# A change to a kernel

A Trainium2 kernel in raw Bass. Each change is traced through the code before it is run; then its result is given, and at the end why.

## The inputs

From the reference program:

~~~python
kernel_name = 'mk_prb_d1_jaxref_r8_9a3f7e'
_drawn_inputs = setup_inputs
def setup_inputs(seed: int=0):
    np.random.seed(seed)
    _w = jnp.asarray
    def _L0_attn_setup():
        import jax, jax.numpy as jnp
        import numpy as np
        B, S, E, H = (4, 256, 128, 16)
        D = E // H
        def _split_heads(x):
            b, s, _ = x.shape
            return x.reshape(b, s, H, D).transpose(0, 2, 1, 3)
        key = jax.random.key(seed)
        ks = jax.random.split(key, 6)
        scale = 1.0 / np.sqrt(E)
        return {'inputs': jax.random.normal(ks[0], (B, S, E), dtype=jnp.float32), 'Wq': jax.random.normal(ks[1], (E, E), dtype=jnp.float32) * scale, 'bq': jnp.zeros((E,), dtype=jnp.float32), 'Wk': jax.random.normal(ks[2], (E, E), dtype=jnp.float32) * scale, 'bk': jnp.zeros((E,), dtype=jnp.float32), 'Wv': jax.random.normal(ks[3], (E, E), dtype=jnp.float32) * scale, 'bv': jnp.zeros((E,), dtype=jnp.float32), 'Wo': jax.random.normal(ks[4], (E, E), dtype=jnp.float32) * scale, 'bo': jnp.zeros((E,), dtype=jnp.float32)}
    _L0_attn_in = _L0_attn_setup()
    def _L0_ffn_setup():
        import jax, jax.numpy as jnp
        import numpy as np
        TOP_K = 2
        key = jax.random.key(seed)
        k0, k1, k2, k3, k4 = jax.random.split(key, 5)
        B, S, D, H, E = (4, 256, 128, 256, 8)
        x = jax.random.normal(k0, (B, S, D), dtype=jnp.float32)
        router_w = jax.random.normal(k1, (E, D), dtype=jnp.float32) * D ** (-0.5)
        w_gate = jax.random.normal(k2, (E, D, H), dtype=jnp.float32) * D ** (-0.5)
        w_up = jax.random.normal(k3, (E, D, H), dtype=jnp.float32) * D ** (-0.5)
        w_down = jax.random.normal(k4, (E, H, D), dtype=jnp.float32) * H ** (-0.5)
        return {'x': x, 'router_w': router_w, 'w_gate': w_gate, 'w_up': w_up, 'w_down': w_down}
    _L0_ffn_in = _L0_ffn_setup()
    _d = {'L0_attn_inputs': _L0_attn_in['inputs'], 'L0_attn_Wq': _L0_attn_in['Wq'], 'L0_attn_bq': _L0_attn_in['bq'], 'L0_attn_Wk': _L0_attn_in['Wk'], 'L0_attn_bk': _L0_attn_in['bk'], 'L0_attn_Wv': _L0_attn_in['Wv'], 'L0_attn_bv': _L0_attn_in['bv'], 'L0_attn_Wo': _L0_attn_in['Wo'], 'L0_attn_bo': _L0_attn_in['bo'], 'L0_ffn_router_w': _L0_ffn_in['router_w'], 'L0_ffn_w_gate': _L0_ffn_in['w_gate'], 'L0_ffn_w_up': _L0_ffn_in['w_up'], 'L0_ffn_w_down': _L0_ffn_in['w_down']}
    _x0 = _d['L0_attn_inputs']
    _d['L0_attn_inputs'] = jax.random.normal(jax.random.fold_in(jax.random.key(seed), 1), (4, 1024, 128), dtype=_x0.dtype)
    del _x0
    return _d
def setup_inputs(seed=0):
    import zlib
    import numpy as np
    out = dict(_drawn_inputs(seed))
    spreads = {'L0_attn_bq': (0.0, 0.8),
     'L0_attn_bk': (0.0, 0.8),
     'L0_attn_bv': (0.0, 0.1),
     'L0_attn_bo': (0.0, 0.1)}
    factors = {}
    for name, (base, spread) in spreads.items():
        noise = np.random.default_rng([zlib.crc32(name.encode()), seed]).standard_normal(out[name].shape)
        drawn = base * np.exp(spread * noise) if base else spread * noise
        out[name] = jnp.asarray(drawn.astype(out[name].dtype))
    for name, factor in factors.items():
        out[name] = (out[name] * factor).astype(out[name].dtype)
    return out
~~~

## The kernel

This version passes the check below. Parts that the changes do not touch are left out, as marked.

~~~python
from contextlib import ExitStack
import numpy as np
import concourse.bass as bass
from concourse import mybir
F32 = mybir.dt.float32
F32R = mybir.dt.float32r
I32 = mybir.dt.int32
U32 = mybir.dt.uint32
BF16 = mybir.dt.bfloat16
ALU = mybir.AluOpType
ACT = mybir.ActivationFunctionType
AX = mybir.AxisListType
P = 128
B, S, E = 4, 1024, 128
H = 16
D = E // H
NE = 8
F = 256
T = B * S
NT = T // P
CH = 512
NC = T // CH
TPC = CH // P
KT = S // P
NP = B * H // 2
PPB = H // 2
# ... lines 27 to 37 stand in the diff
WARM = 24
# ... lines 39 to 65 stand in the diff
    for _job, _slot in (("turn", 2 * (_c - 3)), ("lg", 2 * (_c - 3) + 1), ("q", 3 * (_c - 2)), ("k", 3 * (_c - 2) + 1), ("v", 3 * (_c - 2) + 2)):
        CHUNK_AT.setdefault((_slot // 2 - LX, 2 * (_slot % 2)), []).append((_job, _c))
FILL_AT = [(_slot // 2 - LX, 2 * (_slot % 2)) for _slot in (1, 18, 19, 20, 21)]
UPPER_AT = {u: c for (u, n), jobs in CHUNK_AT.items() for job, c in jobs if job == "k"}
LOGITS_AT = NC - 4 - LX
ROUTE_AT = {r - 5: r for r in range(12)}
SUM_AT = {U - 4 + b: b for b in range(B)}
# ... lines 73 to 85 stand in the diff
        for order in (opened, filled, read):
            order.append(job)
    for job in (("turn", 0), ("turn", 1), ("q", 0), ("k", 0), ("v", 0), ("q", 1), ("k", 1), ("v", 1)):
        plain(job)
    for u in UNITS:
        taken = 0
        for n, (kind, a, b) in enumerate(items_of(u)):
            for job in CHUNK_AT.get((u, n), ()):
                if job[0] != "lg":
                    plain(job)
            if kind == "score":
                plain(("score", u, a, b))
# ... lines 98 to 108 stand in the diff
        if u in OT_AT:
            x_no["out", OT_AT[u]] = len(x_no)
        if u == RANKS_AT:
            x_no["ranks",] = len(x_no)
        if u == IDX_AT:
            x_no["idx",] = len(x_no)
# ... lines 115 to 119 left out
    read_no = {job: n for n, job in enumerate(read)}
    last = {bank: (bank - 4, None) for bank in range(4)}
    bank_of, freed_by = {}, {}
    for job in opened:
# ... lines 124 to 128 left out
        last[bank_of[job]] = (read_no[job], job)
    return {job: n for n, job in enumerate(filled)}, read_no, bank_of, freed_by, x_no
FILL_NO, READ_NO, BANK_OF, FREED_BY, X_NO = numbers()
def build(nc, x, Wq, bq, Wk, bk, Wv, bv, Wo, bo, router_w, w_gate, w_up, w_down, out):
    ctx = ExitStack()
    with ctx:
        ctx.enter_context(nc.allow_non_contiguous_dma(reason="bias columns"))
        def sb(name, shape, dt=F32):
            return ctx.enter_context(nc.sbuf_tensor(name, shape, dt))
        def sem(name):
            return ctx.enter_context(nc.semaphore(name))
        def sems(name, n=2):
            return [sem(f"{name}{k}") for k in range(n)]
        def dram(name, shape, dt):
# ... lines 143 to 149 stand in the diff
        qk = [sb(f"qk{s}", [P, 2, S], F32R) for s in range(NQ)]
        probs = sb("probs", [P, NPB, 2, 2, CH])
        stage = sb("stage", [P, 3, 2, 2, CH])
        qk_st, hi_st, lo_st = (stage[:, k] for k in range(3))
        in_tiles = (stage[:, :, :, :, :].rearrange("p k s z t -> p (k s z t)").bitcast(BF16)[:, 0:2 * NT * 2 * TILES]
                    .rearrange("p (k n w t) -> p k n w t", k=2, n=NT, w=2))
        gu_w = sb("gu_w", [P, 2, 2, F])
        dn_w = sb("dn_w", [P, 2, F // P, E])
        attn = sb("attn", [P, 2, 2, TPC, E])
        y_acc = sb("y_acc", [P, NT, E])
        early = y_acc[:, :, :].rearrange("p n e -> p (n e)")
        gt = early[:, 0:4 * NT * NE].rearrange("p (k n e) -> p k n e", k=4, e=NE)
# ... lines 162 to 169 stand in the diff
        row_f = sb("row_f", [P, 1])
        row_b = sb("row_b", [P, 1], BF16)
        idx = sb("idx", [P, TILES], U32)
        tile_of = sb("tile_of", [P, 2, NT], BF16)
        place_of = sb("place_of", [P, 2, NT], BF16)
        attn_T = sb("attn_T", [P, 2 * TPC, P])
        o_sb = sb("o_sb", [P, 2, CH])
        recip = sb("recip", [P, 2, TPC, 4])
        maxima = sb("maxima", [P, 2, KT, 2, 2])
# ... lines 179 to 186 stand in the diff
        th = sb("th", [P, 2, F])
        gxu = sb("gxu", [P, F])
        hid = sb("hid", [P, 2, F])
        result = sb("result", [P, 3, E])
        xnT = sb("xnT", [P, NC, CH])
        at_places = (xnT[:, :, :].rearrange("p c t -> p (c t)").bitcast(BF16).rearrange("p (k n r) -> p k n r", k=2, n=NT))
        wq, wk, wo = (sb(n, [P, E]) for n in ("wq", "wk", "wo"))
        wv = sb("wv", [P, E])
        rw_cols = sb("rw_cols", [P, NE])
        bcol = sb("bcol", [P, 4])
        bv_bc = sb("bv_bc", [P, P])
        bo_row = sb("bo_row", [P, E])
        rw_in = sb("rw_in", [NE, E])
        ident = sb("ident", [P, P])
        rank = sb("rank", [P, NE])
        before = sb("before", [P, P], BF16)
# ... lines 203 to 211 left out
        tile_f = sb("tile_f", [P, TILES])
# ... lines 213 to 215 left out
        ps = ctx.enter_context(nc.psum_tensor("ps", [P, 8, CH], F32))
# ... lines 217 to 227 left out
        xn_ready, xn_rest, lg_ps, iota_ready, acc_set, added = (sem(n) for n in ("xn_ready", "xn_rest", "lg_ps", "iota_ready", "acc_set", "added"))
# ... lines 229 to 232 left out
        rows_stored, acc_in, sum_step = sem("rows_stored"), sems("acc_in", B), sem("sum_step")
        slots_known, match_step, tiles_ready, places_ready, idx_step, idx_ready = (sem(n) for n in (
            "slots_known", "match_step", "tiles_ready", "places_ready", "idx_step", "idx_ready"))
        qk_in, s_filled, s_read, x_filled, x_read = sems("qk_in", NQ), sem("s_filled"), sem("s_read"), sem("x_filled"), sem("x_read")
        pv_done, o_out, recip_ready = sem("pv_done"), sem("o_out"), sem("recip_ready")
        m_step, m_split, m_in = sem("m_step"), sem("m_split"), sems("m_in")
        gu_in, dn_in, xg_in = sems("gu_in"), sems("dn_in"), sems("xg_in", 4)
        gate_step, gate_ready, hid_step, hid_ready = (sem(n) for n in ("gate_step", "gate_ready", "hid_step", "hid_ready"))
        y_ready, last_ready, y_out, half_done = sem("y_ready"), sem("last_ready"), sem("y_out"), sem("half_done")
        def s_full(*job):
            return FILL_NO[job] + 1
        def s_taken(*job):
            return READ_NO[job] + 1
# ... lines 246 to 249 left out
        def first_of(kind, u):
            return next(i for i in items_of(u) if i[0] == kind)[1:]
        def x_full(*job):
            return X_NO[job] + 1
        block = ctx.enter_context(nc.Block())
        @block.sync
        def _(sp):
            def load_x(b):
                n = NT // B
                sp.dma_start(x_sb[:, b * n:(b + 1) * n, 0:E], x_t[:, b * n:(b + 1) * n, :]).then_inc(x_in[b], 16)
            load_x(0)
            sp.dma_start(wq[:, :], Wq).then_inc(proj_in, 16)
            sp.dma_start(wk[:, :], Wk).then_inc(proj_in, 16)
            sp.dma_start(wv[:, :], Wv).then_inc(proj_in, 16)
            for b in range(1, B):
                load_x(b)
            def store_parts(c):
                s, t = c % 2, slice(c * CH, (c + 1) * CH)
                sp.wait_ge(hi_ready, 2 * c + 1)
                sp.dma_start(q_dram[:, 0, :, t], hi_st[:, s, 0, :]).then_inc(parts_stored[c], 16)
                sp.wait_ge(hi_ready, 2 * c + 2)
                for k in (0, 2) if c != 1 else (0,):
                    sp.dma_start(k_dram[:, k, :, t], hi_st[:, s, 1, :]).then_inc(parts_stored[c], 16)
                sp.wait_ge(lo_ready, 2 * c + 1)
                sp.dma_start(q_dram[:, 1, :, t], lo_st[:, s, 0, :]).then_inc(parts_stored[c], 16)
                sp.wait_ge(lo_ready, 2 * c + 2)
                sp.dma_start(k_dram[:, 1, :, t], lo_st[:, s, 1, :]).then_inc(parts_stored[c], 16)
            def load_pair(p):
                s, b, h0 = p % NQ, p // PPB, 2 * (p % PPB)
                if p >= NQ:
                    sp.wait_ge(s_filled, scores_filled(KT * (p - NQ) + KT - 1))
                for c in range(2 * b, 2 * b + 2):
                    sp.wait_ge(parts_stored[c], 80)
                t = slice(b * S, (b + 1) * S)
                for h in range(2) if p > 0 else (0,):
                    for a in range(2):
                        r = slice(64 * h + 16 * a, 64 * h + 16 * a + 16)
                        sp.dma_start(qk[s][r, 0, :].bitcast(F32),
                                     q_dram[h0 + h, :, :, t].rearrange("k d t -> (k d) t")).then_inc(qk_in[s], 16)
                        sp.dma_start(qk[s][r, 1, :].bitcast(F32),
                                     k_dram[h0 + h, a:a + 2, :, t].rearrange("k d t -> (k d) t")).then_inc(qk_in[s], 16)
            def shift_rows(p):
                sp.wait_ge(s_read, s_taken("shift", p))
                for h in range(2):
                    sp.dma_start(qk[p % NQ][64 * h + 34:64 * h + 36, 0, :].bitcast(F32),
                                 m_rows[16 * h:16 * h + 16, p % 2, :]).then_inc(m_in[p % 2], 16)
            def expert_of(t):
                return nc.values_load(tile_expert[0:1, t:t + 1], engines=[mybir.EngineType.SP], min_val=0, max_val=NE - 1,
                                      skip_runtime_bounds_check_because="it counts how many of seven ends are passed")
            def load_gate_up(t):
# ... lines 300 to 307 stand in the diff
                e = expert_of(t)
                sp.dma_start(dn_w[:, t % 2, :, :], w_down[bass.ds(e, 1)].rearrange("a (k p) d -> p (a k) d", p=P)).then_inc(dn_in[t % 2], 16)
            store_parts(0)
# ... lines 311 to 313 left out
            for u in UNITS:
                if u - 1 in UPPER_AT:
                    store_parts(UPPER_AT[u - 1])
                if u >= 0 and u % KT == 0 and u // KT + NQ - 1 < NP:
                    load_pair(u // KT + NQ - 1)
                if u == 4:
                    sp.dma_start(acc_dram[P:P + T, :], x.rearrange("b s e -> (b s) e")).then_inc(acc_set, 16)
                    sp.dma_start(acc_dram[0:P, :], x[0, 0:P, :]).then_inc(acc_set, 16)
                if u == FF0 - 6:
                    sp.wait_ge(routed, 1)
                    for t in range(2):
                        load_gate_up(t)
                        load_down(t)
                if u == max(ROUTE_AT) + 2:
                    sp.wait_ge(zeros_ready, 1)
# ... lines 329 to 345 stand in the diff
            for b in range(B - 1):
                sp.wait_ge(y_ready, b + 1)
                sp.dma_start(out_t[:, b * n:(b + 1) * n, :], y_acc[:, b * n:(b + 1) * n, :]).then_inc(y_out, 16)
            for a in range(2):
                r = slice((B - 1) * n + a * TPC, (B - 1) * n + (a + 1) * TPC)
                sp.wait_ge(last_ready, a + 1)
                sp.dma_start(out_t[:, r, :], y_acc[:, r, :]).then_inc(y_out, 16)
            sp.wait_ge(y_out, 16 * (B + 1))
        @block.gpsimd
        def _(pool):
            pool.memset(ident[:, :], 0.0).then_inc(ident_step, 1)
            pool.wait_ge(ident_step, 1)
            pool.affine_select(out=ident[:, :], in_=ident[:, :], compare_op=ALU.not_equal, fill=1.0, base=0,
# ... lines 359 to 377 left out
            pool.memset(zeros, 0.0).then_inc(zeros_ready, 1)
# ... lines 379 to 386 left out
            def number_tiles(k):
                one, nth = in_tiles[:, k, :, 1, :], in_tiles[:, k, :, 0, :]
                pool.wait_ge(match_step, 2 * k + 2)
                pool.tensor_tensor(nth, one, iota_b[:, 1:NT + 1].rearrange("p (n a) -> p n a", a=1).broadcast_to([P, NT, TILES]),
                                   ALU.mult).then_inc(tiles_ready, 1)
                pool.wait_ge(tiles_ready, 2 * k + 1)
                pool.tensor_tensor(one, one, row_b[:, 0:1].rearrange("p (n a) -> p n a", a=1).broadcast_to([P, NT, TILES]),
                                   ALU.mult).then_inc(tiles_ready, 1)
# ... lines 395 to 397 left out
            def clear_shift(p):
                pool.wait_ge(s_filled, scores_filled(KT * (p - NQ) + KT - 1))
# ... lines 400 to 403 left out
            clear_shift(NQ + 1)
            def fetch_rows(t):
                if t >= 4:
# ... lines 407 to 413 stand in the diff
            def gate_of(t):
                s = t % 4
# ... lines 416 to 424 stand in the diff
            def hidden(t):
                s = t % 2
                pool.wait_ge(s_read, s_taken("up", t))
                pool.tensor_tensor(gxu[:, :], gu[:, s, 0, :], gu[:, s, 1, :], ALU.mult).then_inc(hid_step, 1)
                pool.tensor_scalar(th[:, s, :], th[:, s, :], 1.0, 0.5, ALU.add, ALU.mult).then_inc(hid_step, 1)
                pool.wait_ge(hid_step, 2 * t + 2)
                if t >= 2:
                    pool.wait_ge(s_filled, s_full("rows", t))
                pool.tensor_tensor(hid[:, s, :], gxu[:, :], th[:, s, :], ALU.mult).then_inc(hid_ready, 1)
                pool.wait_ge(hid_ready, t + 1)
            def add_result(t):
                pool.wait_ge(s_read, s_taken("rows", t + 2))
                if t == 0:
                    pool.wait_ge(acc_set, 32)
                else:
                    pool.wait_ge(added, 16 * t)
# ... lines 441 to 447 stand in the diff
                gate_of(t)
# ... lines 449 to 457 stand in the diff
            act.dma_start(bcol[:, 1:2], bk.rearrange("(e a) -> e a", a=1)).then_inc(small_in, 16)
            act.dma_start(bcol[:, 2:3], bv.rearrange("(e a) -> e a", a=1)).then_inc(small_in, 16)
            act.dma_start(rw_in[:, :], router_w).then_inc(small_in, 16)
            act.dma_start(bo_row[:, :], bo.rearrange("(a e) -> a e", a=1).broadcast_to([P, E])).then_inc(small_in, 16)
# ... lines 462 to 473 left out
            def take_turn(c):
                job = ("turn", c)
                act.wait_ge(s_filled, s_full(*job))
                act.activation(xnT[:, c, :], ps[:, BANK_OF[job], :], ACT.Copy).then_inc(s_read, 1)
            def take_q(c):
# ... lines 479 to 481 left out
                act.wait_ge(s_filled, s_full(*job))
                act.activation(qk_st[:, c % 2, 0, :], ps[:, BANK_OF[job], :], ACT.Identity, bias=bcol[:, 3:4], scale=SCALE).then_inc(s_read, 1)
            def take_k(c):
                job = ("k", c)
                act.wait_ge(s_filled, s_full(*job))
                act.activation(qk_st[:, c % 2, 1, :], ps[:, BANK_OF[job], :], ACT.Identity, bias=bcol[:, 1:2]).then_inc(s_read, 1)
            def take_v(c):
                job = ("v", c)
                act.wait_ge(s_filled, s_full(*job))
                act.activation(v_all[:, c * TPC:(c + 1) * TPC, :, 0:D],
                               ps[:, BANK_OF[job], :].rearrange("p (n h d) -> p n h d", h=H, d=D), ACT.Copy).then_inc(s_read, 1)
# ... lines 493 to 505 left out
            act.activation(rw_cols[:, :], ps[:, 7, 0:NE], ACT.Copy).then_inc(rw_ready, 1)
            act.wait_ge(const_step, NE + 2)
# ... lines 508 to 528 left out
            def weights(u, h, q):
                if u >= NPB:
                    act.wait_ge(pv_done, u - NPB + 1)
                job = ("score", u, h, q)
                act.wait_ge(s_filled, s_full(*job))
                act.activation(probs[:, u % NPB, q, h, :], ps[:, BANK_OF[job], :], ACT.Exp).then_inc(s_read, 1)
            def take_out(p):
                act.wait_ge(pv_done, KT * p + KT)
                if p >= 2:
                    act.wait_ge(x_filled, x_full("out", p - 2))
                act.activation(o_sb[:, p % 2, :], ps[:, 7, :], ACT.Copy).then_inc(o_out, 1)
            def take_shift(p):
                job = ("shift", p)
                act.wait_ge(s_filled, s_full(*job))
                if p >= 2:
                    act.wait_ge(m_in[p % 2], 32 * (p // 2))
                act.activation(m_rows[:, p % 2, :], ps[0:32, BANK_OF[job], 0:P], ACT.Copy).then_inc(s_read, 1)
# ... lines 546 to 561 stand in the diff
                act.wait_ge(s_filled, s_full(*job))
                if t >= 2:
                    act.wait_ge(hid_ready, t - 1)
                act.activation(th[:, s, :], ps[:, BANK_OF[job], 0:F], ACT.Tanh, scale=0.5)
                act.activation(gu[:, s, 0, :], ps[:, BANK_OF[job], 0:F], ACT.Copy).then_inc(s_read, 1)
            def take_up(t):
                job = ("up", t)
                act.wait_ge(s_filled, s_full(*job))
                act.activation(gu[:, t % 2, 1, :], ps[:, BANK_OF[job], 0:F], ACT.Copy).then_inc(s_read, 1)
            def take_expert(job, c):
                if job == "rows":
                    take_rows(c)
                if job == "gate":
                    take_gate(c)
                if job == "up":
                    take_up(c)
            def take_attn(b, a):
                job = ("at", b, a)
                act.wait_ge(s_filled, s_full(*job))
                if b >= 1:
                    act.wait_ge(s_filled, s_full("yo", b - 1, a))
                act.activation(attn_T[:, a * TPC:(a + 1) * TPC, :].rearrange("p n q -> p (n q)"), ps[:, BANK_OF[job], :], ACT.Copy).then_inc(s_read, 1)
            def take_proj(b, a):
# ... lines 585 to 591 stand in the diff
            for u in UNITS:
                if u == RANKS_AT:
                    gate_exp()
                taken = 0
                for n, (kind, h, q) in enumerate(items_of(u)):
                    for job in CHUNK_AT.get((u, n), ()):
                        take_chunk_job(*job)
                    if kind == "score":
                        weights(u, h, q)
                        taken += 1
                        if u in EXPERT_AT and taken == PIECE_BEHIND[EXPERT_AT[u][0]]:
                            take_expert(*EXPERT_AT[u])
                if u == LOGITS_AT:
                    act.wait_ge(lg_ps, NC)
                    act.activation(lg[:, :, :].rearrange("p n e -> p (n e)"), ps[:, 7, 0:NT * NE], ACT.Copy).then_inc(lg_ready, 1)
# ... lines 607 to 616 left out
        def _(dve):
            step_no = [0]
            def then(ins):
                step_no[0] += 1
                ins.then_inc(mom_step, 1)
# ... lines 622 to 627 left out
            for e in range(NE):
                dve.memset(rank[:, e:e + 1], float(NE - e)).then_inc(const_step, 1)
# ... lines 630 to 638 left out
            def norm(c):
                for j in range(TPC):
                    n = c * TPC + j
                    dve.tensor_scalar(x_sb[:, n, 0:E], x_sb[:, n, 0:E], mom[:, 0, n:n + 1], mom[:, 1, n:n + 1],
                                      ALU.subtract, ALU.mult).then_inc(xn_ready, 1)
# ... lines 644 to 695 left out
            def route(part):
                per_tile, in_tile = (slot_map[:, k].rearrange("p e n -> p (e n)") for k in (2, 1))
                place = gt[:, 0].rearrange("p n e -> p (n e)").rearrange("p (e n) -> p e n", e=NE)
                first = place[:, :, 0:1].rearrange("p e n -> p (e n)")
                last = slot_map[:, 0, :, NT - 1:NT].rearrange("p e n -> p (e n)")
# ... lines 701 to 751 left out
                if part == 11:
# ... lines 753 to 755 left out
                    dve.scalar_tensor_tensor(place_of[:, :, :], tile_of[:, :, :], -float(P), slot_f[:, :, :], ALU.mult, ALU.add).then_inc(slots_known, 1)
                    dve.tensor_copy(tile_expert[:, :], tile_f[:, :]).then_inc(routed, 1)
# ... lines 758 to 760 left out
                    for k in range(2):
                        dve.tensor_tensor(col(2 + k), gm[:, 4, k, :], gm[:, 5, 1, :], ALU.mult).then_inc(rows_ready, 1)
                        dve.tensor_scalar(col(k), gm[:, 7, k, :], -1.0, float(NE), ALU.mult, ALU.add).then_inc(rows_ready, 1)
            def match_tiles(i):
# ... lines 765 to 769 left out
                dve.tensor_tensor(in_tiles[:, k, n, 1, :], iota_b[:, 0:TILES].rearrange("p (a t) -> p a t", a=1).broadcast_to([P, 16, TILES]),
                                  tile_of[:, k, n].rearrange("p (n a) -> p n a", a=1).broadcast_to([P, 16, TILES]),
                                  ALU.is_equal).then_inc(match_step, 1)
            def match_places(i):
                k, n = i // 4, slice(8 * (i % 4), 8 * (i % 4) + 8)
                if i == 0:
                    dve.wait_ge(s_read, s_taken("v", NC - 1))
                    dve.wait_ge(lg_ready, 1)
                dve.tensor_tensor(at_places[:, k, n, :], iota_b[:, :].rearrange("p (a r) -> p a r", a=1).broadcast_to([P, 8, P]),
                                  place_of[:, k, n].rearrange("p (n a) -> p n a", a=1).broadcast_to([P, 8, P]),
                                  ALU.is_equal).then_inc(places_ready, 1)
            def take_idx():
                i = X_NO["idx",]
                dve.wait_ge(x_filled, i + 1)
                two = ps[:, x_bank(i), 0:2 * TILES].rearrange("p (w t) -> p w t", w=2)
                dve.tensor_copy(idx_f, two[:, 1, :]).then_inc(idx_step, 1)
                dve.wait_ge(idx_step, 1)
                dve.scalar_tensor_tensor(idx_f, two[:, 0, :], float(P), idx_f, ALU.mult, ALU.add).then_inc(x_read, 1)
                dve.wait_ge(x_read, i + 1)
                dve.tensor_scalar(idx[:, :], idx_f, row_f[:, 0:1], None, ALU.max).then_inc(idx_ready, 1)
            def reduce(x, h, k):
                i = X_NO["max", x, h, k]
                p, qt = x // KT, x % KT
                dve.wait_ge(x_filled, i + 1)
# ... lines 794 to 800 stand in the diff
                lo = m_parts[:, s, :, 1, :].rearrange("p h t -> p t h")
                dve.tensor_tensor(larger[:, s], maxima[:, s, :, :, 0], maxima[:, s, :, :, 1], ALU.min).then_inc(m_step, 1)
                dve.wait_ge(m_step, 2 * p + 1)
                dve.tensor_scalar(hi.bitcast(I32), larger[:, s].bitcast(I32), TOP, None, ALU.bitwise_and).then_inc(m_step, 1)
                dve.wait_ge(m_step, 2 * p + 2)
                dve.tensor_tensor(lo, larger[:, s], hi, ALU.subtract).then_inc(m_split, 1)
            def divide(p):
# ... lines 808 to 812 left out
                if hp == 0 and b >= 2:
                    dve.wait_ge(s_filled, s_full("at", b - 2, 1))
                for q in range(2):
                    ins = dve.tensor_tensor(attn[:, b % 2, q, :, 16 * hp:16 * hp + 16].rearrange("p n (h d) -> p n h d", d=D),
# ... lines 817 to 819 left out
                ins.then_inc(x_read, 1)
            def last_sum(a):
                job, n = ("yo", B - 1, a), (2 * (B - 1) + a) * TPC
                dve.wait_ge(s_filled, s_full(*job))
                if a == 0:
                    dve.wait_ge(sum_step, B)
                dve.tensor_tensor(y_acc[:, n:n + TPC, :], x_sb[:, n:n + TPC, 0:E], ps[:, BANK_OF[job], :].rearrange("p (n e) -> p n e", e=E),
                                  ALU.add).then_inc(last_ready, 1)
            def sum_batch(b):
# ... lines 829 to 832 left out
                dve.tensor_tensor(x_sb[:, n, 0:E], x_sb[:, n, 0:E],
                                  bo_row[:, :].rearrange("p (a e) -> p a e", a=1).broadcast_to([P, NT // B, E]), ALU.add).then_inc(sum_step, 1)
                if b < B - 1:
                    dve.wait_ge(sum_step, b + 1)
# ... lines 837 to 848 stand in the diff
                    dve.wait_ge(lg_ready, 1)
                    dve.wait_ge(filled_up, 1)
                    dve.memset(ps[:, 7, :], 0.0).then_inc(pv_zero, 1)
# ... lines 852 to 868 left out
        def _(pe):
# ... lines 870 to 872 left out
            def s_room(*job):
                before_it = FREED_BY[job]
                if before_it == "maxima":
                    pe.wait_ge(x_read, last_max + 1)
                elif before_it is not None:
                    pe.wait_ge(s_read, s_taken(*before_it))
                return BANK_OF[job]
            def turn_norm(c):
# ... lines 881 to 884 left out
                bank = s_room("turn", c)
                for j in range(TPC):
                    mm = pe.transpose(ps[:, bank, j * P:(j + 1) * P], x_sb[:, c * TPC + j, 0:E], ident[:, :])
                mm.then_inc(s_filled, 1)
            def project(job, c, weights):
                pe.wait_ge(s_read, s_taken("turn", c))
                bank = s_room(job, c)
                pe.matmul(ps[:, bank, :], weights[:, :], xnT[:, c, :], start=True, stop=True).then_inc(s_filled, 1)
            def project_v(c):
                bank = s_room("v", c)
                for j in range(TPC):
                    mm = pe.matmul(ps[:, bank, j * E:(j + 1) * E], xnT[:, c, j * P:(j + 1) * P], wv[:, :], start=True, stop=True)
                mm.then_inc(s_filled, 1)
            def logits(c):
                pe.wait_ge(s_read, s_taken("turn", c))
                for n in range(c * TPC, (c + 1) * TPC):
                    mm = pe.matmul(ps[:, 7, n * NE:(n + 1) * NE], xnT[:, c, (n - c * TPC) * P:(n - c * TPC + 1) * P], rw_cols[:, :],
# ... lines 902 to 930 left out
            pe.matmul(ps[:, 5, 0:E], bv_bc[:, :], wo[:, :], start=True, stop=True).then_inc(bo_ps, 1)
# ... lines 932 to 934 left out
            def fill(i):
                if i == 1:
                    pe.wait_ge(lg_ready, 1)
                for _ in range(FILL):
                    mm = pe.matmul(ps[:, 7, CH - P:CH], ident[:, :], ident[:, :], start=True, stop=True)
                if i == len(FILL_AT) - 1:
                    mm.then_inc(filled_up, 1)
            def ranks():
                pe.wait_ge(chosen_ready, 1)
                pe.wait_ge(before_step, 2)
                bank = x_room(X_NO["ranks",])
# ... lines 946 to 948 left out
            def slot_rows():
                bank = x_room(X_NO["idx",])
                pe.wait_ge(places_ready, 8)
                pe.wait_ge(tiles_ready, 4)
                for k in range(2):
                    for n in range(NT):
                        mm = pe.matmul(ps[:, bank, 0:2 * TILES], at_places[:, k, n, :], in_tiles[:, k, n, :, :].rearrange("p w t -> p (w t)"),
                                       start=(k == 0 and n == 0), stop=(k == 1 and n == NT - 1))
                mm.then_inc(x_filled, 1)
            def x_room(i):
                if i == 0:
                    pe.wait_ge(bo_ready, 1)
                if i > last_max:
                    pe.wait_ge(x_read, i)
                elif i >= 3:
                    pe.wait_ge(x_read, i - 2)
                return x_bank(i)
            def score(u, h, q):
                p, kt = u // KT, u % KT
                t, r = qk[p % NQ], slice(64 * h, 64 * h + ROWS)
                if kt == 0 and (h, q) == first_of("score", u):
                    pe.wait_ge(m_in[p % 2], 32 * (p // 2 + 1))
                bank = s_room("score", u, h, q)
                pe.matmul(ps[:, bank, :], t[r, 1, kt * P:(kt + 1) * P], t[r, 0, q * CH:(q + 1) * CH],
                          start=True, stop=True).then_inc(s_filled, 1)
# ... lines 974 to 980 stand in the diff
                pe.matmul(ps[:, bank, :], t[r, 0, qt * P:(qt + 1) * P], t[r, 1, k * CH:(k + 1) * CH],
                          start=True, stop=True).then_inc(x_filled, 1)
            def weigh(v):
                p, kt = v // KT, v % KT
                pe.wait_ge(s_read, scores_taken(v))
# ... lines 986 to 990 left out
                n, h0 = (p // PPB) * KT + kt, 2 * (p % PPB)
                for h in range(2):
                    for q in range(2):
                        j = 2 * h + q
                        mm = pe.matmul(ps[32 * j:32 * j + VC, 7, :], v_all[:, n, h0 + h, :], probs[:, v % NPB, q, h, :],
                                       start=(kt == 0), stop=(kt == KT - 1))
                mm.then_inc(pv_done, 1)
            def turn_shift(p):
                pe.wait_ge(m_split, p + 1)
                bank = s_room("shift", p)
                pe.transpose(ps[0:32, bank, 0:P], m_parts[:, p % 2].rearrange("p h k t -> p (h k t)"), ident[:, :]).then_inc(s_filled, 1)
            def turn_out(p):
                pe.wait_ge(o_out, p + 1)
                bank = x_room(X_NO["out", p])
                for n in range(TPC):
                    mm = pe.transpose(ps[:, bank, n * P:(n + 1) * P], o_sb[:, p % 2, n * P:(n + 1) * P], ident[:, :])
# ... lines 1007 to 1040 stand in the diff
                for n in range(TPC):
                    mm = pe.transpose(ps[:, bank, n * P:(n + 1) * P], attn[:, b % 2, a, n, :], ident[:, :])
                mm.then_inc(s_filled, 1)
            def project_attn(b, a):
                pe.wait_ge(s_read, s_taken("at", b, a))
                bank = s_room("yo", b, a)
                for n in range(TPC):
                    mm = pe.matmul(ps[:, bank, n * E:(n + 1) * E], attn_T[:, a * TPC + n, :], wo[:, :], start=True, stop=True)
                mm.then_inc(s_filled, 1)
            for u in UNITS:
                for n, (kind, a, b) in enumerate(items_of(u)):
                    for job in CHUNK_AT.get((u, n), ()):
# ... lines 1053 to 1060 stand in the diff
                        expert_part(*EXPERT_AT[u], a, b)
                if 0 <= u - LV < U:
                    weigh(u - LV)
                if u in MT_AT:
                    turn_shift(MT_AT[u])
# ... lines 1066 to 1086 left out
        args.append(nc.dram_tensor(name, a.shape, mybir.dt.from_np(a.dtype), kind="ExternalInput").ap())
# ... lines 1088 to 1090 left out
~~~

## The check

Each version is built for the chip and then run in the instruction-level simulator with its race detector on. The run must end, and the outputs must be finite and agree with the reference within bounds. A version can fail by a data race, a semaphore race, a deadlock, NaN or inf, wrong values, a read of memory that it has not written, or a refusal by the build. The simulator fills memory that was never written with NaN and refuses most reads of bytes that still belong to an earlier tile.

## Change 1, to the kernel above

~~~diff
--- before.py
+++ after.py
@@ -27,11 +27,12 @@
 U = NP * KT
 ROWS = 64
 VC = D + 1
-LX = 11
+LX = 12
 LV = 2
 NPB = 4
 NQ = 4
 XW = E + 4
+RW = E + 64 + 4
 SCALE = float(np.float32(1.0) / np.sqrt(np.float32(D)))
 EPS = 1e-5
 BIG = 1.7e38
@@ -39,27 +40,32 @@
 BRIDGE = 28
 FILL = 4
 TOP = -4096
-TILES = 2 * NT + NE
+USED = 2 * NT + NE - 1
+TILES = USED + 1
 FF0 = 28
 LOADS = 16 * 8
 PLAIN = (("max", 0, 0), ("score", 1, 0), ("max", 0, 1), ("score", 1, 1), ("max", 1, 0), ("score", 0, 0), ("max", 1, 1), ("score", 0, 1))
-HIDDEN = (("max", 0, 0), ("score", 1, 0), ("piece", 0, 0), ("score", 1, 1), ("piece", 0, 1), ("max", 1, 0),
-          ("max", 0, 1), ("piece", 1, 0), ("score", 0, 0), ("piece", 1, 1), ("score", 0, 1), ("max", 1, 1))
-ROWS_DOWN = (("piece", 0, 0), ("score", 1, 0), ("max", 1, 0), ("piece", 0, 1), ("max", 0, 0), ("max", 1, 1), ("score", 0, 0),
-             ("piece", 1, 0), ("score", 0, 1), ("piece", 1, 1), ("max", 0, 1), ("score", 1, 1))
-PIECE_BEHIND = {"rows": 3, "gate": 4, "up": 4}
+GATE = (("max", 1, 0), ("score", 0, 0), ("piece", 0, 0), ("score", 1, 0), ("max", 1, 1), ("piece", 0, 1), ("next", 1, 0),
+        ("piece", 0, 2), ("piece", 0, 3), ("score", 1, 1), ("score", 0, 1), ("next", 1, 1))
+UP = (("past", 0, 0), ("score", 1, 0), ("piece", 1, 0), ("score", 0, 0), ("past", 0, 1), ("piece", 1, 1), ("max", 0, 0),
+      ("piece", 1, 2), ("piece", 1, 3), ("score", 0, 1), ("score", 1, 1), ("max", 0, 1))
+ROWS_DOWN = (("piece", 0, 0), ("score", 1, 0), ("piece", 0, 1), ("max", 1, 0), ("piece", 0, 2), ("score", 1, 1), ("piece", 0, 3),
+             ("max", 1, 1), ("score", 0, 0), ("piece", 1, 0), ("max", 0, 0), ("piece", 1, 1), ("score", 0, 1),
+             ("piece", 1, 2), ("max", 0, 1), ("piece", 1, 3))
+WITH = {"rows": ROWS_DOWN, "gate": GATE, "up": UP}
+LAST_PART = {"rows": (1, 3), "gate": (0, 3), "up": (1, 3)}
+PIECE_BEHIND = {"rows": 4, "gate": 4, "up": 4}
 ALONE = (("max", 0, 0), ("max", 1, 0), ("max", 0, 1), ("max", 1, 1))
 LAST = (("score", 1, 0), ("score", 0, 0), ("score", 1, 1), ("score", 0, 1))
-EXPERT_AT = {FF0 + 3 * c: ("rows", c) for c in range(TILES + 2)}
-for _t in range(TILES):
+EXPERT_AT = {FF0 + 3 * c: ("rows", c) for c in range(USED + 2)}
+for _t in range(USED):
     EXPERT_AT[FF0 + 3 * _t + 1], EXPERT_AT[FF0 + 3 * _t + 2] = ("gate", _t), ("up", _t)
-HALF_NO = {EXPERT_AT[u]: n for n, u in enumerate(sorted(EXPERT_AT))}
-MT_AT = {KT * p + KT - LX: p for p in range(NP)}
 EV_AT = {KT * p + KT - 1 + LV: p for p in range(NP)}
 OT_AT = {KT * p + KT + LV: p for p in range(NP)}
 AT_AT = {KT * (PPB * b + PPB) + LV + 2: b for b in range(B)}
 YO_AT = {KT * (PPB * b + PPB) + LV + 3: b for b in range(B)}
 UNITS = range(-LX, U + LV + 4)
+LAST_S = U - LX
 REST = range(2, NC)
 CHUNK_AT = {(-LX, 0): [(_job, 2) for _job in ("turn", "lg", "q", "k", "v")]}
 for _c in range(3, NC):
@@ -73,13 +79,19 @@
 RANKS_AT = -1
 MATCH_AT = {7 + i: i for i in range(12)}
 IDX_AT = 24
-LAST_S = U - LX
 def items_of(u):
     if u in EXPERT_AT:
-        items = ROWS_DOWN if EXPERT_AT[u][0] == "rows" else HIDDEN
+        items = WITH[EXPERT_AT[u][0]]
     else:
         items = LAST if u >= LAST_S else ALONE if u < 0 else PLAIN
-    return [i for i in items if not (i[0] == "score" and not 0 <= u < U) and not (i[0] == "max" and u >= LAST_S)]
+    return [i for i in items if not (i[0] == "score" and not 0 <= u < U) and not (i[0] in AHEAD and u >= LAST_S)]
+AHEAD = {"max": 0, "next": 1, "past": -1}
+MAXIMA = [(u, u + LX + AHEAD[i[0]]) + i[1:] for u in UNITS for i in items_of(u) if i[0] in AHEAD]
+FIRST_MAX = {p: next(m for m in MAXIMA if m[1] // KT == p) for p in range(NP)}
+SPLIT_AT = {max(m[0] for m in MAXIMA if m[1] // KT == p): p for p in range(NP)}
+MT_AT = {u + 1: p for u, p in SPLIT_AT.items()}
+def first_piece(u):
+    return next(i for i in items_of(u) if i[0] == "piece")
 def numbers():
     opened, filled, read, x_no = [], [], [], {}
     def plain(job):
@@ -98,11 +110,11 @@
                 taken += 1
                 if u in EXPERT_AT and taken == PIECE_BEHIND[EXPERT_AT[u][0]]:
                     read.append(EXPERT_AT[u])
-            if kind == "max":
-                x_no["max", u + LX, a, b] = len(x_no)
-            if kind == "piece" and (a, b) == (0, 0):
+            if kind in AHEAD:
+                x_no["max", u + LX + AHEAD[kind], a, b] = len(x_no)
+            if kind == "piece" and ("piece", a, b) == first_piece(u):
                 opened.append(EXPERT_AT[u])
-            if kind == "piece" and (a, b) == (1, 1):
+            if kind == "piece" and (a, b) == LAST_PART[EXPERT_AT[u][0]]:
                 filled.append(EXPERT_AT[u])
         if u in MT_AT:
             plain(("shift", MT_AT[u]))
@@ -143,7 +155,7 @@
             return nc.dram_tensor(name, shape, dt).ap()
         q_dram = dram("q_parts", [H, 2, D, T], F32)
         k_dram = dram("k_parts", [H, 3, D, T], F32)
-        rows_dram = dram("rows", [P + T, XW], F32)
+        rows_dram = dram("rows", [P + T, RW], F32)
         acc_dram = dram("acc", [P + T, E], F32)
         x_sb = sb("x_sb", [P, NT, XW])
         v_all = sb("v_all", [P, NT, H, VC])
@@ -162,8 +174,8 @@
         slot_map = early[:, 4 * NT * NE:7 * NT * NE].rearrange("p (k e n) -> p k e n", k=3, e=NE)
         over = early[:, 7 * NT * NE:8 * NT * NE].rearrange("p (e n) -> p e n", e=NE)
         tile_e = early[:, 8 * NT * NE:8 * NT * NE + TILES * NE].rearrange("p (t e) -> p t e", e=NE)
-        zeros = early[:, 2688:2688 + XW]
-        idx_f = early[:, 2688 + XW:2688 + XW + TILES]
+        zeros = early[:, 2688:2688 + RW]
+        idx_f = early[:, 2688 + RW:2688 + RW + TILES]
         iota_i = sb("iota_i", [P, P], I32)
         iota_b = sb("iota_b", [P, P], BF16)
         row_i = sb("row_i", [P, 1], I32)
@@ -179,8 +191,8 @@
         larger = sb("larger", [P, 2, KT, 2])
         m_parts = sb("m_parts", [P, 2, 2, 2, KT])
         m_rows = sb("m_rows", [32, 2, P])
-        xg = sb("xg", [P, 4, XW])
-        xg_T = sb("xg_T", [P, 2, P])
+        xg = sb("xg", [P, 4, RW])
+        xg_T = sb("xg_T", [P, 2, 2, P])
         gate_is = sb("gate_is", [P, 2, 2])
         gate = sb("gate", [P, 4])
         gu = sb("gu", [P, 2, 2, F])
@@ -300,8 +312,9 @@
                 if t >= 2:
                     sp.wait_ge(s_filled, s_full("up", t - 2))
                 e = expert_of(t)
-                sp.dma_start(gu_w[:, t % 2, 0, :], w_gate[bass.ds(e, 1)].rearrange("a d f -> (a d) f")).then_inc(gu_in[t % 2], 16)
-                sp.dma_start(gu_w[:, t % 2, 1, :], w_up[bass.ds(e, 1)].rearrange("a d f -> (a d) f")).then_inc(gu_in[t % 2], 16)
+                for h, w in enumerate((w_gate, w_up)):
+                    sp.dma_start(gu_w[64 * h:64 * h + 64, t % 2, :, :],
+                                 w[bass.ds(e, 1)].rearrange("a (k p) f -> p (a k) f", p=64)).then_inc(gu_in[t % 2], 16)
             def load_down(t):
                 if t >= 2:
                     sp.wait_ge(s_filled, s_full("rows", t))
@@ -329,17 +342,19 @@
                     sp.dma_start(rows_dram[0:P, :], zeros).then_inc(rows_stored, 16)
                     sp.wait_ge(rows_ready, 4)
                     sp.wait_ge(xn_rest, NT - 2 * TPC)
-                    sp.dma_start(rows_dram[P:P + T, :].rearrange("(n p) e -> p n e", p=P), x_sb[:, :, :]).then_inc(rows_stored, 16)
+                    for to, n, first in ((0, E, 0), (E, 64, 0), (E + 64, 4, E)):
+                        sp.dma_start(rows_dram[P:P + T, to:to + n].rearrange("(n p) e -> p n e", p=P),
+                                     x_sb[:, :, first:first + n]).then_inc(rows_stored, 16)
                 if u in MT_AT:
                     shift_rows(MT_AT[u])
                 if u - 1 in EXPERT_AT:
                     job, c = EXPERT_AT[u - 1]
-                    if job == "rows" and 2 <= c < TILES:
+                    if job == "rows" and 2 <= c < USED:
                         load_down(c)
-                    if job == "up" and c + 2 < TILES:
+                    if job == "up" and c + 2 < USED:
                         load_gate_up(c + 2)
             n = NT // B
-            sp.wait_ge(added, 16 * TILES)
+            sp.wait_ge(added, 16 * USED)
             for b in range(B):
                 sp.dma_start(x_sb[:, b * n:(b + 1) * n, 0:E],
                              acc_dram[P + b * S:P + (b + 1) * S, :].rearrange("(m p) e -> p m e", p=P)).then_inc(acc_in[b], 16)
@@ -407,7 +422,7 @@
                     pool.wait_ge(s_filled, s_full("rows", t - 4))
                 pool.indirect_dma_start(out=xg[:, t % 4, :], out_offset=None, in_=rows_dram,
                                         in_offset=bass.IndirectOffsetOnAxis(ap=idx[:, t:t + 1], axis=0)).then_inc(xg_in[t % 4], 16)
-            pool.wait_ge(rows_stored, 32)
+            pool.wait_ge(rows_stored, 64)
             pool.wait_ge(idx_ready, 1)
             for t in range(3):
                 fetch_rows(t)
@@ -416,9 +431,9 @@
                 pool.wait_ge(xg_in[s], 16 * (t // 4 + 1))
                 if t >= 4:
                     pool.wait_ge(s_read, s_taken("rows", t - 2))
-                pool.tensor_scalar(gate_is[:, 0, :], xg[:, s, E:E + 2], tile_f[:, t:t + 1], None, ALU.is_equal).then_inc(gate_step, 1)
+                pool.tensor_scalar(gate_is[:, 0, :], xg[:, s, E + 64:E + 66], tile_f[:, t:t + 1], None, ALU.is_equal).then_inc(gate_step, 1)
                 pool.wait_ge(gate_step, 2 * t + 1)
-                pool.tensor_tensor(gate_is[:, 1, :], gate_is[:, 0, :], xg[:, s, E + 2:E + 4], ALU.mult).then_inc(gate_step, 1)
+                pool.tensor_tensor(gate_is[:, 1, :], gate_is[:, 0, :], xg[:, s, E + 66:E + 68], ALU.mult).then_inc(gate_step, 1)
                 pool.wait_ge(gate_step, 2 * t + 2)
                 pool.tensor_tensor(gate[:, s:s + 1], gate_is[:, 1, 0:1], gate_is[:, 1, 1:2], ALU.add).then_inc(gate_ready, 1)
                 pool.wait_ge(gate_ready, t + 1)
@@ -441,7 +456,7 @@
                 pool.indirect_dma_start(out=acc_dram, out_offset=bass.IndirectOffsetOnAxis(ap=idx[:, t:t + 1], axis=0),
                                         in_=result[:, t % 3, :], in_offset=None, compute_op=ALU.add).then_inc(added, 16)
             cleared = NQ + 2
-            for t in range(TILES):
+            for t in range(USED):
                 if cleared < NP and KT * (cleared - NQ + 1) <= FF0 + 3 * t - 1:
                     clear_shift(cleared)
                     cleared += 1
@@ -449,9 +464,9 @@
                 hidden(t)
                 if t >= 1:
                     add_result(t - 1)
-                if t + 3 < TILES:
+                if t + 3 < USED:
                     fetch_rows(t + 3)
-            add_result(TILES - 1)
+            add_result(USED - 1)
         @block.scalar
         def _(act):
             act.dma_start(bcol[:, 0:1], bq.rearrange("(e a) -> e a", a=1)).then_inc(small_in, 16)
@@ -546,16 +561,16 @@
             def take_rows(c):
                 job = ("rows", c)
                 act.wait_ge(s_filled, s_full(*job))
-                if c < TILES:
+                if c < USED:
                     if c >= 2:
                         act.wait_ge(s_filled, s_full("up", c - 2))
-                    ins = act.activation(xg_T[:, c % 2, :], ps[:, BANK_OF[job], 0:P], ACT.Copy)
+                    ins = act.activation(xg_T[:, c % 2].rearrange("p k n -> p (k n)"), ps[:, BANK_OF[job], 0:2 * P], ACT.Copy)
                 if c >= 2:
                     t = c - 2
                     act.wait_ge(gate_ready, t + 1)
                     if t >= 3:
                         act.wait_ge(added, 16 * (t - 2))
-                    ins = act.activation(result[:, t % 3, :], ps[:, BANK_OF[job], P:P + E], ACT.Copy, scale=gate[:, t % 4:t % 4 + 1])
+                    ins = act.activation(result[:, t % 3, :], ps[:, BANK_OF[job], 2 * P:2 * P + E], ACT.Copy, scale=gate[:, t % 4:t % 4 + 1])
                 ins.then_inc(s_read, 1)
             def take_gate(t):
                 job, s = ("gate", t), t % 2
@@ -585,7 +600,7 @@
                 job, n = ("yo", b, a), (2 * b + a) * TPC
                 if b == 0 and a == 0:
                     act.wait_ge(rows_ready, 4)
-                    act.wait_ge(rows_stored, 32)
+                    act.wait_ge(rows_stored, 64)
                     act.wait_ge(idx_ready, 1)
                 act.wait_ge(s_filled, s_full(*job))
                 act.activation(y_acc[:, n:n + TPC, :].rearrange("p n q -> p (n q)"), ps[:, BANK_OF[job], :], ACT.Copy).then_inc(s_read, 1)
@@ -794,7 +809,7 @@
                 dve.tensor_reduce(maxima[:, p % 2, qt, h, k:k + 1], ps[:, x_bank(i), :], AX.X, ALU.max, negate=True).then_inc(x_read, 1)
             def split_max(p):
                 s = p % 2
-                dve.wait_ge(x_read, max(x_full("max", KT * p + KT - 1, h, k) for h in range(2) for k in range(2)))
+                dve.wait_ge(x_read, max(x_full("max", x, h, k) for _, x, h, k in MAXIMA if x // KT == p))
                 if p >= 2:
                     dve.wait_ge(s_filled, s_full("shift", p - 2))
                 hi = m_parts[:, s, :, 0, :].rearrange("p h t -> p t h")
@@ -837,12 +852,11 @@
                     dve.wait_ge(s_read, s_taken("yo", b, 1))
                     dve.tensor_tensor(y_acc[:, n, :], y_acc[:, n, :], x_sb[:, n, 0:E], ALU.add).then_inc(y_ready, 1)
             for u in UNITS:
-                if 0 <= u + LX < U:
-                    for kind, h, k in items_of(u):
-                        if kind == "max":
-                            reduce(u + LX, h, k)
-                    if (u + LX) % KT == KT - 1:
-                        split_max((u + LX) // KT)
+                for kind, h, k in items_of(u):
+                    if kind in AHEAD:
+                        reduce(u + LX + AHEAD[kind], h, k)
+                if u in SPLIT_AT:
+                    split_max(SPLIT_AT[u])
                 if u in UPPER_AT:
                     upper(UPPER_AT[u])
                 if u == 0:
@@ -974,7 +988,7 @@
             def find_max(x, h, k):
                 p, qt = x // KT, x % KT
                 t, r = qk[p % NQ], slice(64 * h, 64 * h + ROWS)
-                if qt == 0 and (h, k) == first_of("max", x - LX):
+                if (x, h, k) == FIRST_MAX[p][1:]:
                     pe.wait_ge(qk_in[p % NQ], LOADS * (p // NQ + 1))
                     pe.wait_ge(pads_ready, 4 * NQ + 2 * max(p - NQ + 1, 0))
                 bank = x_room(X_NO["max", x, h, k])
@@ -1007,34 +1021,38 @@
                 mm.then_inc(x_filled, 1)
             def expert_part(job, c, h, part):
                 r = slice(64 * h, 64 * h + 64)
-                if (h, part) == (0, 0):
-                    s_room(job, c)
-                if (h, part) == (1, 0):
-                    pe.wait_ge(half_done, HALF_NO[job, c] + 1)
-                bank = BANK_OF[job, c]
-                mm = None
+                bank, mm = BANK_OF[job, c], None
                 if job == "rows":
-                    if c >= 2:
+                    if (h, part) == (0, 0):
+                        s_room(job, c)
+                    if (h, part) == (1, 0):
+                        pe.wait_ge(half_done, c + 1)
+                    if c >= 2 and part < 2:
                         t, s = c - 2, c % 2
                         if (h, part) == (0, 0):
                             pe.wait_ge(dn_in[s], 16 * (t // 2 + 1))
                             pe.wait_ge(hid_ready, t + 1)
-                        mm = pe.matmul(ps[:, bank, P:P + E], hid[r, s, part * P:(part + 1) * P], dn_w[r, s, part, :],
-                                       start=(h == 0 and part == 0), stop=(h == 1 and part == 1 and c >= TILES))
-                    if c < TILES and part == 1:
-                        if h == 0:
+                        mm = pe.matmul(ps[:, bank, 2 * P:2 * P + E], hid[r, s, part * P:(part + 1) * P], dn_w[r, s, part, :],
+                                       start=(h == 0 and part == 0), stop=(h == 1 and part == 1 and c >= USED))
+                    if c < USED and part >= 2:
+                        k = part - 2
+                        if h == 0 and k == 0:
                             pe.wait_ge(xg_in[c % 4], 16 * (c // 4 + 1))
-                        mm = pe.matmul(ps[:, bank, 64 * h:64 * h + 64], xg[r, c % 4, 0:E], ident[r, r],
-                                       start=(h == 0 and c < 2), stop=(h == 1), is_transpose=True)
+                        mm = pe.matmul(ps[:, bank, k * P + 64 * h:k * P + 64 * h + 64], xg[r, c % 4, 64 * k:64 * k + P], ident[r, r],
+                                       start=(h == 0 and c < 2 and k == 0), stop=(h == 1 and k == 1), is_transpose=True)
+                    if part == (3 if c < USED else 1):
+                        mm.then_inc(half_done if h == 0 else s_filled, 1)
                 else:
-                    s, a = c % 2, ("gate", "up").index(job)
-                    if (h, part) == (0, 0):
-                        pe.wait_ge(gu_in[s], 32 * (c // 2 + 1))
-                        pe.wait_ge(s_read, s_taken("rows", c))
-                    mm = pe.matmul(ps[:, bank, part * P:(part + 1) * P], gu_w[r, s, a, part * P:(part + 1) * P], xg_T[r, s, :],
-                                   start=(h == 0 and part == 0), stop=(h == 1 and part == 1))
-                if part == 1:
-                    mm.then_inc(half_done if h == 0 else s_filled, 1)
+                    s, n, k = c % 2, part // 2, part % 2
+                    if part == 0:
+                        s_room(job, c)
+                        if job == "gate":
+                            pe.wait_ge(gu_in[s], 32 * (c // 2 + 1))
+                            pe.wait_ge(s_read, s_taken("rows", c))
+                    mm = pe.matmul(ps[:, bank, n * P:(n + 1) * P], gu_w[r, s, (k + h) % 2, n * P:(n + 1) * P], xg_T[r, s, k, :],
+                                   start=(part == 0), stop=(part == 3))
+                    if part == 3:
+                        mm.then_inc(s_filled, 1)
             def turn_attn(b, a):
                 pe.wait_ge(x_read, x_full("out", PPB * b + PPB - 1))
                 bank = s_room("at", b, a)
@@ -1053,8 +1071,8 @@
                         chunk_job(*job)
                     if (u, n) in FILL_AT:
                         fill(FILL_AT.index((u, n)))
-                    if kind == "max":
-                        find_max(u + LX, a, b)
+                    if kind in AHEAD:
+                        find_max(u + LX + AHEAD[kind], a, b)
                     if kind == "score":
                         score(u, a, b)
                     if kind == "piece":
~~~

### Trace

1. Hunks in order.
 - Constants: `LX` 11→12, new `RW` = 196, `USED` = 71, `TILES` still 72. New item lists `GATE`, `UP`, `ROWS_DOWN`, with pieces numbered up to 3; `LAST_PART`; `EXPERT_AT` over `USED`.
 - `items_of`, `AHEAD`, `MAXIMA`, `FIRST_MAX`, `SPLIT_AT`, `MT_AT`: order of the maxima jobs on `x_filled`/`x_read`.
 - `numbers()`: an expert job is opened at its first piece and filled at `LAST_PART`.
 - `rows_dram` 196 wide; in `y_acc` the `zeros` view widened and the `idx_f` view moved; `xg`, `xg_T` enlarged.
 - `load_gate_up`: layout of `gu_w`. Row store becomes three DMAs, `rows_stored` 64.
 - Pool: gate columns and `USED`. ACT: `take_rows` columns, `rows_stored` wait. DVE: `reduce`/`split_max` placement.
 - PE: `find_max` first-use test, `expert_part` rewritten (`half_done`, `s_filled`), unit loop.

2. Is 71 tiles enough? There are 2T = 8192 = 64·128 assignments over 8 experts. With all eight experts partly filled, the remainders sum to a non-zero multiple of 128, so the full tiles number at most 63, giving 63 + 8 = 71. With fewer partial experts the count is lower. `USED` = 71 holds. Entry 71 of `idx` is merely unread.

3. Are all maxima produced once? At u = -12, `ALONE` gives x = 0. For tile 0, `GATE` at u = 29 gives x = 41 (h = 1) and, by "next", x = 42 (h = 1). `UP` at u = 30 gives x = 41 (h = 0) by "past" and x = 42 (h = 0). `ROWS_DOWN` at 31 gives x = 43. Last trips: `UP` for t = 70 is u = 240, x = 251 and 252; rows 71 at u = 241 gives 253; `PLAIN` at 242 and 243 gives 254 and 255; `LAST_S` = 244 drops the rest. All 256 are covered. DVE walks the same `items_of` in the same order as PE. `split_max` waits for the largest `x_full` over the pair, and `MT_AT` is one unit after the last max of the pair. `shift_rows` therefore rewrites rows of `qk` only after that pair's maxima. This closes.

4. Views. `tile_e` ends at 2048 + 576 = 2624, `zeros` is 2688:2884, `idx_f` 2884:2956, and `y_acc` has 4096 columns. No overlap. SBUF growth is 1024 bytes for `xg` and 1024 for `xg_T` per partition. Some allocations are left out, so a total cannot be formed.

5. Row layout. The stores put features 0..127 at columns 0:128, features 0..63 again at 128:192, and the four extras at 192:196. Pool reads `E + 64:E + 66` and `E + 66:E + 68`, that is 192:194 and 194:196. `rows_stored` receives 16 + 3·16 = 64, matching both printed waits.

6. Weight layout. For h the DMA writes `gu_w[64h+p, s, k, f]` = w_h[64k+p, f]. Each load adds 2·16 = 32 to `gu_in`, matching the wait. `xg_T[:, s, 0]` has natural features. `xg_T[:, s, 1]` comes from columns 64:192, so partitions 0..63 hold features 64..127 and partitions 64..127 hold 0..63. Gate, h = 0, k = 1: block `(1+0)%2` = 1 against features 64..127. Up, h = 1, k = 0: block 1 against partitions 64..127 of the natural copy, features 64..127; k = 1: block 0 against features 0..63. All agree.

7. Accumulation in gate and up: part 0 has `start`, parts 2 and 3 use columns P:2P. The Trainium skill's PSUM page says a first matmul clears the bits of the whole bank and a later one overwrites where the bit is clear, so part 2 overwrites and part 3 adds. All four parts of a job use one row tile, so dropping `half_done` there leaves no two row tiles in one bank. The rows job still uses both, ordered by `half_done` ≥ c + 1: one increment per rows job, count agrees.

8. Rows job with c ≥ 2: down uses columns 256:384, the transposes 0:64, 128:192, then 64:128, 192:256, each written once after the `start` of piece (0, 0). For c < 2 the start falls on h = 0, k = 0. `take_rows` reads 0:256 and 256:384. `xg_T` is overwritten only after `s_full("up", c - 2)`. This closes for c < 71.

9. Numbering against real increments on `s_filled`. `numbers()` appends the rows job to `filled` at piece (1, 3) for every c. PE increments with `if part == (3 if c < USED else 1)`. For c = 0..70 both are at (1, 3). For c = 71 (u = 241) and c = 72 (u = 244) the increment is at piece (1, 1). Does any other `s_filled` job lie between? The list reads
 `("piece", 1, 1), ("score", 0, 1), ("piece", 1, 2), ("max", 0, 1), ("piece", 1, 3)`.
 The score lies between, and `score` ends in `.then_inc(s_filled, 1)`.

10. Trace of u = 241. Let N increments precede piece (1, 1). By `numbers()`, score (241, 0, 1) has `FILL_NO` = N, so `s_full` = N + 1, and rows 71 has `s_full` = N + 2. On PE the down matmul of (1, 1) makes the count N + 1, and the score matmul makes it N + 2. ACT in `weights(241, 0, 1)` waits for N + 1, then reads `ps[:, BANK_OF[job], :]`. That wait is met by the rows matmul. The score matmul that writes this bank is issued after it and nothing printed makes ACT wait for it.

11. Could another wait close it? In `weights`, the only other wait is `pv_done` ≥ u - NPB + 1, which concerns unit 237 and older. `take_expert` for rows has `PIECE_BEHIND` 4, so its wait for N + 2 comes after the fourth `weights`, too late. The bank's previous reader only orders the write after older reads. So the read of the score bank and the write by PE are unordered. The engines run apart; the PSUM page also makes simultaneous TensorE write and ScalarE read of one bank × quadrant a collision. The same happens at u = 244.

12. Is it a semaphore race? Both increments come from PE, whose matmuls complete in program order per the TensorE page, so the count that meets the wait is determined. What is missing is the order between two accesses to a PSUM bank. No cycle arises: the total number of increments is unchanged, and later values line up again at N + 2.

13. Weighing. Layouts, `gu_in`, `rows_stored`, `half_done` and the maxima order close. The swapped fill order for rows 71 and 72 leaves the exp of score (241, 0, 1) reading a bank that the score matmul may still be writing or has not written. It is present on every schedule as a missing order. Stale or wrong weights would follow only after it. The forecast is a data race on a PSUM bank.

Verdict before the run: it fails with a data race (chance of passing: 4 in 100).

### Result

The version failed with a data race.

~~~text
PsumBankConflict: PSUM bank conflict (core 0): Activation READ(ps) and the earlier PE WRITE(ps) both use PSUM bank 1, partitions 0-31, and nothing orders them: the earlier instruction is PE instruction #4518 and engine Activation is only synchronized with PE instructions through #4517.
Prior Instruction I-18559 :  PE Matmult wait:S[s_read]>=1253 out=[dt.float32@ps_set+512:[[4096, 128], [1, 512]]] in=[dt.float32r@qk2_set+512:[[2048, 64], [1, 512]], dt.float32r@qk2_set+1152:[[2048, 64], [1, 128]]] start_tensor_calc=True stop_tensor_calc=True tile_size=(64, 128) tile_position=(0, 0)  update:S[s_filled]++1
Current Instruction I-7924 : ACT Activation wait:S[s_filled]>=1256 out=[dt.float32@probs_set+3072:[[8192, 128], [1, 512]]] in=[dt.float32@ps_set+512:[[4096, 128], [1, 512]], 0, 1, 0] func=ActivationFunctionType.Exp  update:S[s_read]++1
~~~

## Trying a fix

Steps 9 and 10 found this fault. PE #4518 is score (241, 0, 1), writing bank 1; Activation's `s_filled` ≥ 1256 is met by #4517, the down matmul of rows 71. `numbers()` must number rows 71 and 72 at piece (1, 1), since parts 2 and 3 issue no matmul there.

~~~diff
--- before.py
+++ after.py
@@ -115,5 +115,5 @@
             if kind == "piece" and ("piece", a, b) == first_piece(u):
                 opened.append(EXPERT_AT[u])
-            if kind == "piece" and (a, b) == LAST_PART[EXPERT_AT[u][0]]:
+            if kind == "piece" and (a, b) == ((1, 1) if EXPERT_AT[u] in (("rows", USED), ("rows", USED + 1)) else LAST_PART[EXPERT_AT[u][0]]):
                 filled.append(EXPERT_AT[u])
         if u in MT_AT:
~~~

Rows 71 and 72 now take the number before score (u, 0, 1), the order in which PE increments, so that score's exp waits for its own matmul. The opening and reading orders stay, no wait is added, and the totals are unchanged. Jobs up to rows 70 keep their numbers. What remains is a fault in the last units or in the final sums that the stop at u = 241 hid; the traced layouts and counts there agree. Chance of passing: 90 in 100.

The patched version passed the check.

The patched version passed, which confirms the numbering of rows 71 and 72 for the drawn inputs; it was not run on a chip. The patch cures the fault: each wait again names its own matmul. It adds no wait, and every part of the change stays. The one line mends both u = 241 and u = 244. The piece that books the job and PE's `if part == (3 if c < USED else 1)` are still written separately and have to be kept alike.

## Why change 1 failed

The deciding rule comes from the message: same bank and partitions, no order. Before the change, `numbers()` booked every rows job at piece (1, 1), and PE incremented there too, by `if part == 1`, so the two agreed for the last jobs as well.

The Trainium skill's PSUM page makes a TensorE write meeting a ScalarE read in one bank × quadrant a hardware error with wrong data. The code lets ACT start as the score matmul follows, so the same collision is possible on a chip (not run).

The trace in hindsight. The forecast was right. Steps 9 and 10 decided it. Step 8 is false where its "each written once" takes in the down columns: 256:384 take four matmuls, parts 0 and 1 for both h, and accumulate; only the four transpose ranges are written once per job. The same fault named at u = 244 follows from the code but is not in the message; the patched version removes it too. The pass also bears out, for the simulator and the inputs drawn, the weight layout, the 71 tiles and the maxima order, and shows that SBUF space suffices, which step 4 left open because of omitted lines.

To carry over. When a table of semaphore values is built separately from the instructions, compare the item at which each job is booked with the item at which it increments, also for the final jobs that skip pieces. Look for another incrementing job between the two items.
